# A change to a kernel

A Trainium2 kernel in raw Bass. Each change is traced through the code before it is run; then its result is given, and at the end why.

## The inputs

From the reference program:

~~~python
kernel_name = 'mk_xattn_ffn_d1_seqx_r8_95a137'
~~~

The reference program's inputs, by name, type and shape:

~~~text
x: float32 [4, 256, 128]
ctx_1024: float32 [4, 64, 128]
L0_xattn_Wq: float32 [128, 1024]
L0_xattn_Wk: float32 [128, 1024]
L0_xattn_Wv: float32 [128, 1024]
L0_xattn_Wo: float32 [1024, 128]
L0_ffn_router_w: float32 [32, 128]
L0_ffn_expert_weights: float32 [32, 128, 128]
~~~

## The kernel

This version passes the check below.

~~~python
from contextlib import ExitStack
import numpy as np
import concourse.bass as bass
from concourse import mybir
F32 = mybir.dt.float32
F32R = mybir.dt.float32r
U32 = mybir.dt.uint32
ALU = mybir.AluOpType
ACT = mybir.ActivationFunctionType
AX = mybir.AxisListType
P = 128
B, N, D = 4, 256, 128
M = 64
H, DH = 16, 64
E = 32
NT = B * N // P
TB = N // P
C = H * DH // P
BANK = 512
EB = BANK // D
EC = E // EB
EPS = 1e-5
WARM_UP = 8
SCALE = DH ** -0.5
DVE_MERGED = 1
def dve_chunks(j):
    return (2, 6, 7) if j < NT - 1 else (1, 3, 5, 7)
SUMMED_BY_PE = 2
FB = 4
ABUFS = 6
def of_k(b):
    return [("K", b, half) for half in range(2)]
def of_v(b):
    return [("V", b, half) for half in range(2)]
def of_g(b):
    return [("G", b, half, head) for half in range(2) for head in range(2)]
def of_u(b):
    return [("U", b, half) for half in range(2)]
def of_f(j, *chunks):
    return [("F", j, c) for c in chunks] if 0 <= j < NT else []
JOBS = [job for step in (
    of_k(0), of_g(0), of_v(0), of_u(0), of_k(2), of_v(2), of_u(1), of_g(2),
    of_f(0, 0, 1, 2, 3, 4, 5, 6, 7), of_u(2),
    of_f(1, 0, 1, 2, 3, 4, 5, 6, 7), of_u(3),
    *(of_f(j, 0, 1, 2, 3, 4, 5, 6, 7) for j in range(2, NT))) for job in step]
TURNS = [(j, c) for j in range(NT) for c in range(EC)]
PLACE = {job: n for n, job in enumerate(JOBS)}
FILLS = [job for job in JOBS if job[0] != "F"]
def by_act(f):
    return True
def by_dve(f):
    return f[0] == "G"
def act_fills(n):
    return sum(by_act(f) for f in FILLS[:n])
def dve_fills(n):
    return sum(by_dve(f) for f in FILLS[:n])
def filled(what, b):
    return FILLS.index((what, b // 2 * 2, 1, 1) if what == "G" else (what, b, 1)) + 1
def build(nc, x, xT, ctxT, wk, wqT, wv, wo, rwT, we, ident_d, iota_d, out):
    with ExitStack() as ctx:
        def sb(name, shape, dt=F32):
            return ctx.enter_context(nc.sbuf_tensor(name, shape, dt))
        def sem(name):
            return ctx.enter_context(nc.semaphore(name))
        x_in = sb("x_in", [P, NT, D])
        ctx_t = sb("ctx_t", [P, B, M])
        wk_sb = sb("wk_sb", [P, H * DH])
        abuf_sb = sb("abuf_sb", [P, ABUFS, BANK])
        wq_sb = sb("wq_sb", [P, C, P])
        wv_sb = sb("wv_sb", [P, H * DH])
        wo_sb = sb("wo_sb", [P, C, D])
        rw_sb = sb("rw_sb", [P, E])
        we_sb = sb("we_sb", [P, E * D])
        we_hi = sb("we_hi", [P, E * D], F32R)
        we_lo = sb("we_lo", [P, E * D], F32R)
        ident = sb("ident", [P, P])
        iota = sb("iota", [P, E])
        warm = sb("warm", [P, 1])
        zeros = sb("zeros", [P, P])
        kt = sb("kt", [P, C, B, M])
        vt_bd = sb("vt_bd", [P, C, B, 2 * M])
        g_hi = sb("g_hi", [P, B, H * M], F32R)
        g_lo = sb("g_lo", [P, B, H * M], F32R)
        u_sb = sb("u_sb", [P, B, C, D])
        wq_sum = sb("wq_sum", [P, C])
        wq_mean = sb("wq_mean", [P, C])
        xin_hi = sb("xin_hi", [P, NT, P], F32R)
        xin_lo = sb("xin_lo", [P, NT, P], F32R)
        mhalf = sb("mhalf", [P, NT])
        st1 = sb("st1", [P, NT, 6])
        mv1 = sb("mv1", [P, NT, 2])
        ve1 = sb("ve1", [P, NT])
        rstd1 = sb("rstd1", [P, NT])
        nmax = sb("nmax", [P, 2, H])
        prob = sb("prob", [P, 2, H, M])
        psum_h = sb("psum_h", [P, 2, H])
        rsum_h = sb("rsum_h", [P, 2, H])
        at = sb("at", [P, 2, C, P])
        x1 = sb("x1", [P, NT, D])
        st2 = sb("st2", [P, NT, 6])
        mv2 = sb("mv2", [P, NT, 2])
        ve2 = sb("ve2", [P, NT])
        rstd2 = sb("rstd2", [P, NT])
        shift2 = sb("shift2", [P, NT])
        xn = sb("xn", [P, 2, D])
        xt = sb("xt", [P, 2, P])
        xt_hi = sb("xt_hi", [P, 2, P], F32R)
        xt_lo = sb("xt_lo", [P, 2, P], F32R)
        lg = sb("lg", [P, 2, E])
        top8 = sb("top8", [P, 2, 8])
        ntop = sb("ntop", [P, 2, 1])
        idx8 = sb("idx8", [P, 2, 8], U32)
        places = sb("places", [P, 2, E, 2])
        m12 = sb("m12", [P, 2, E])
        es = sb("es", [P, 2, 1])
        er = sb("er", [P, 2, 1])
        wt = sb("wt", [P, 2, E])
        acc = sb("acc", [P, 2, 2, D])
        abuf = [abuf_sb[:, n, :] for n in range(ABUFS)]
        pacc = sb("pacc", [P, 2, BANK])
        pfold = sb("pfold", [P, 2 * D])
        psum2 = sb("psum2", [P, 2, D])
        o_sb = x_in
        xin_t = x1
        sim = ctx.enter_context(nc.psum_tensor("sim", [P, 2 * BANK], F32))
        attn_ps, misc_ps, *slot_ps = [
            ctx.enter_context(nc.psum_tensor(n, [P, BANK], F32))
            for n in ("attn_ps", "misc_ps", *(f"slot{n}_ps" for n in range(FB)))]
        xnT_ps = misc_ps[:, P:2 * P]
        av_ps = misc_ps[:, 2 * P:3 * P]
        logits_ps = misc_ps[:, 3 * P:3 * P + E]
        el_ps = misc_ps[:, 3 * P + E:3 * P + 2 * E]
        ld = {n: sem(f"ld_{n}") for n in ("ctx", "wk0", "wk1", "wq0", "wq1", "x0", "x1", "xT0", "xT1", "ident",
                                          "iota", "wv", "wo", "rw", "we0", "we1", "we2", "we3")}
        out_stored = sem("out_stored")
        zeroed = sem("zeroed")
        zeros_ready = sem("zeros_ready")
        fill_ready = sem("fill_ready")
        fill_act = sem("fill_act")
        fill_dve = sem("fill_dve")
        stats1 = sem("stats1")
        ve1_ready = sem("ve1_ready")
        rstd1_ready = sem("rstd1_ready")
        wq_summed = sem("wq_summed")
        wq_mean_done = sem("wq_mean_done")
        wq_ready = [sem("wq0_ready"), sem("wq1_ready")]
        xin_hi_ready = sem("xin_hi_ready")
        xin_lo_ready = sem("xin_lo_ready")
        we_hi_ready = sem("we_hi_ready")
        we_lo_ready = sem("we_lo_ready")
        sim_ready = sem("sim_ready")
        nmax_done = sem("nmax_done")
        shifted = sem("shifted")
        exp_done = sem("exp_done")
        sum_done = sem("sum_done")
        rsum_ready = sem("rsum_ready")
        norm_done = sem("norm_done")
        attnT_ready = sem("attnT_ready")
        attnT_copied = sem("attnT_copied")
        av_ready = sem("av_ready")
        x1_done = sem("x1_done")
        stats2 = sem("stats2")
        ve2_ready = sem("ve2_ready")
        rstd2_ready = sem("rstd2_ready")
        shift2_ready = sem("shift2_ready")
        xn_ready = sem("xn_ready")
        xnT_ready = sem("xnT_ready")
        xt_ready = sem("xt_ready")
        xt_hi_ready = sem("xt_hi_ready")
        xt_split = sem("xt_split")
        logits_ready = sem("logits_ready")
        logits_copied = sem("logits_copied")
        top_done = sem("top_done")
        ntop_ready = sem("ntop_ready")
        idx_done = sem("idx_done")
        places_done = sem("places_done")
        m12_done = sem("m12_done")
        el_ready = sem("el_ready")
        er_done = sem("er_done")
        w_ready = sem("w_ready")
        ffn_ready = sem("ffn_ready")
        acc_step = sem("acc_step")
        act_weighed = sem("act_weighed")
        pool_added = sem("pool_added")
        folded = sem("folded")
        banks_summed = sem("banks_summed")
        half_merged = sem("half_merged")
        acc_merged = sem("acc_merged")
        o_ready = sem("o_ready")
        block = ctx.enter_context(nc.Block())
        def in_dve(k):
            return sum(c in dve_chunks(j) for j, c in TURNS[:k])
        def banks_of_pool(j):
            return EC - len(dve_chunks(j)) - SUMMED_BY_PE * (j == NT - 1)
        def in_act(k):
            return k - in_dve(k)
        def dve_steps(j):
            return EB * in_dve(EC * j)
        def adds(j):
            return in_act(EC * j) - j
        def bank_of(job):
            return slot_ps[PLACE[job] % FB]
        def g_pair(g, job):
            _, b, half, head = job
            return g[:, b:b + 2, half * BANK:(half + 1) * BANK].rearrange("p b (c h k) -> p b c h k", c=4, h=2)[:, :, :, head, :]
        def g_bank(ps):
            return ps[:, :].rearrange("p (c b k) -> p b c k", c=4, b=2)
        def steps(first=2):
            for i in range(first, NT + 2):
                yield (i, *(0 <= i - d < NT for d in range(2)))
        @block.sync
        def _(sp):
            sp.dma_start(ctx_t[:, :, :], ctxT).then_inc(ld["ctx"], 16)
            for n in range(2):
                w = slice(n * C // 2, (n + 1) * C // 2)
                sp.dma_start(wq_sb[:, w, :], wqT[:, w, :]).then_inc(ld[f"wq{n}"], 16)
                if n == 0:
                    w = slice(H * DH // 2, H * DH)
                    sp.dma_start(wk_sb[:, w], wk[:, w]).then_inc(ld["wk1"], 16)
            sp.dma_start(xin_t[:, 0:4, :], xT[:, 0:4, :]).then_inc(ld["xT0"], 16)
            sp.dma_start(x_in[:, 0:4, :], x[:, 0:4, :]).then_inc(ld["x0"], 16)
            sp.dma_start(wv_sb[:, :], wv).then_inc(ld["wv"], 16)
            sp.dma_start(wo_sb[:, :, :], wo).then_inc(ld["wo"], 16)
            sp.dma_start(ident[:, :], ident_d).then_inc(ld["ident"], 16)
            sp.dma_start(xin_t[:, 4:8, :], xT[:, 4:8, :]).then_inc(ld["xT1"], 16)
            sp.dma_start(x_in[:, 4:8, :], x[:, 4:8, :]).then_inc(ld["x1"], 16)
            sp.dma_start(iota[:, :], iota_d).then_inc(ld["iota"], 16)
            sp.dma_start(rw_sb[:, :], rwT).then_inc(ld["rw"], 16)
            for n in range(4):
                w = slice(n * E * D // 4, (n + 1) * E * D // 4)
                sp.dma_start(we_sb[:, w], we[:, w]).then_inc(ld[f"we{n}"], 16)
            for j in range(NT):
                sp.wait_ge(o_ready, j + 1)
                sp.dma_start(out[:, j, :], o_sb[:, j, :]).then_inc(out_stored, 16)
            sp.wait_ge(out_stored, 16 * NT)
        @block.tensor
        def _(pe):
            taken = iter(JOBS)
            def take(job):
                assert next(taken) == job, job
                n = PLACE[job] - FB
                if n < 0:
                    return
                before = JOBS[n]
                if before[0] != "F":
                    f = FILLS.index(before) + 1
                    if by_act(before):
                        pe.wait_ge(fill_act, act_fills(f))
                    if by_dve(before):
                        pe.wait_ge(fill_dve, dve_fills(f))
                elif before[2] in dve_chunks(before[1]):
                    pe.wait_ge(acc_step, EB * in_dve(EC * before[1] + before[2] + 1))
                else:
                    pe.wait_ge(act_weighed, in_act(EC * before[1] + before[2] + 1))
            def fill_k(b, half):
                take(("K", b, half))
                if b == 0:
                    if half == 0:
                        pe.wait_ge(ld["ctx"], 16)
                    pe.wait_ge(ld[f"wk{half}"], 16)
                ps = bank_of(("K", b, half))
                for q in range(4):
                    c = 4 * half + q
                    mm = nc.tensor.matmul(ps[:, q * P:(q + 1) * P], wk_sb[:, c * P:(c + 1) * P], ctx_t[:, b:b + 2, :],
                                          start=True, stop=True)
                mm.then_inc(fill_ready, 1)
            def fill_g(b, half):
                take(("G", b, half, 0))
                take(("G", b, half, 1))
                k = FILLS.index(("K", b, half)) + 1
                pe.wait_ge(fill_act, act_fills(k))
                if b == 0:
                    pe.wait_ge(wq_ready[half], 1)
                for q in range(4):
                    c = 4 * half + q
                    for head in range(2):
                        rows = slice(head * DH, (head + 1) * DH)
                        mm = nc.tensor.matmul(bank_of(("G", b, half, head))[:, q * P:(q + 1) * P],
                                              wq_sb[rows, c, :], kt[rows, c, b:b + 2, :], start=True, stop=True)
                        if q == 3:
                            mm.then_inc(fill_ready, 1)
            def fill_v(b, half):
                take(("V", b, half))
                if b == 0 and half == 0:
                    pe.wait_ge(ld["wv"], 16)
                ps = bank_of(("V", b, half))
                for q in range(4):
                    c = 4 * half + q
                    mm = nc.tensor.matmul(ps[:, q * P:(q + 1) * P], wv_sb[:, c * P:(c + 1) * P], ctx_t[:, b:b + 2, :],
                                          start=True, stop=True)
                mm.then_inc(fill_ready, 1)
            def fill_u(b, half):
                take(("U", b, half))
                v = FILLS.index(("V", b // 2 * 2, half)) + 1
                pe.wait_ge(fill_act, act_fills(v))
                if b == 0:
                    pe.wait_ge(ld["wo"], 16)
                ps = bank_of(("U", b, half))
                for q in range(4):
                    c = 4 * half + q
                    mm = nc.tensor.matmul(ps[:, q * P:(q + 1) * P], vt_bd[:, c, b, :], wo_sb[:, c, :],
                                          start=True, stop=True)
                mm.then_inc(fill_ready, 1)
            def scores(i):
                b = i // TB
                if i:
                    pe.wait_ge(shifted, i)
                if i % TB == 0:
                    pe.wait_ge(fill_dve, dve_fills(filled("G", b)))
                if i % 4 == 0:
                    pe.wait_ge(xin_lo_ready, i // 4 + 1)
                for s in range(2):
                    w = slice(s * BANK, (s + 1) * BANK)
                    nc.tensor.matmul(sim[:, w], xin_hi[:, i, :], g_hi[:, b, w], start=True, stop=False)
                    nc.tensor.matmul(sim[:, w], xin_hi[:, i, :], g_lo[:, b, w], start=False, stop=False)
                    mm = nc.tensor.matmul(sim[:, w], xin_lo[:, i, :], g_hi[:, b, w], start=False, stop=True)
                mm.then_inc(sim_ready, 1)
            def turn_attn(i, half):
                if half == 0:
                    pe.wait_ge(norm_done, i + 1)
                if 2 * i + half >= 1:
                    pe.wait_ge(attnT_copied, 2 * i + half)
                for q in range(4):
                    c = 4 * half + q
                    mm = nc.tensor.transpose(attn_ps[:, q * P:(q + 1) * P],
                                             prob[:, i % 2, 2 * c:2 * c + 2, :], ident[:, :])
                mm.then_inc(attnT_ready, 1)
            def attend(i):
                pe.wait_ge(attnT_copied, 2 * i + 2)
                if i:
                    pe.wait_ge(w_ready, i)
                if i % TB == 0:
                    pe.wait_ge(fill_act, act_fills(filled("U", i // TB)))
                for c in range(C):
                    mm = nc.tensor.matmul(av_ps, at[:, i % 2, c, :], u_sb[:, i // TB, c, :],
                                          start=(c == 0), stop=(c == C - 1))
                mm.then_inc(av_ready, 1)
            def turn_xn(i):
                pe.wait_ge(xn_ready, i + 1)
                nc.tensor.transpose(xnT_ps, xn[:, i % 2, :], ident[:, :]).then_inc(xnT_ready, 1)
            def router(i):
                pe.wait_ge(xt_split, i + 1)
                if i == 0:
                    pe.wait_ge(ld["rw"], 16)
                nc.tensor.matmul(logits_ps, xt[:, i % 2, :], rw_sb[:, :], start=True, stop=True).then_inc(logits_ready, 1)
            def ffn(j, *chunks):
                if not 0 <= j < NT:
                    return
                for c in chunks:
                    take(("F", j, c))
                    if c == 0:
                        pe.wait_ge(xt_split, j + 1)
                    if j == 0 and c % 2 == 0:
                        pe.wait_ge(we_lo_ready, c // 2 + 1)
                    o = bank_of(("F", j, c))[:, :]
                    w = slice(c * BANK, (c + 1) * BANK)
                    nc.tensor.matmul(o, xt_hi[:, j % 2, :], we_hi[:, w], start=True, stop=False)
                    nc.tensor.matmul(o, xt_hi[:, j % 2, :], we_lo[:, w], start=False, stop=False)
                    nc.tensor.matmul(o, xt_lo[:, j % 2, :], we_hi[:, w], start=False,
                                     stop=True).then_inc(ffn_ready, 1)
            def sum_banks():
                for n in range(in_act(EC * NT) - SUMMED_BY_PE, in_act(EC * NT)):
                    pe.wait_ge(act_weighed, n + 1)
                    for q in range(EB):
                        mm = nc.tensor.matmul(attn_ps[:, 0:D], ident[:, :], abuf[n % len(abuf)][:, q * D:(q + 1) * D],
                                              start=(n == in_act(EC * NT) - SUMMED_BY_PE and q == 0),
                                              stop=(n == in_act(EC * NT) - 1 and q == EB - 1))
                mm.then_inc(banks_summed, 1)
            pe.wait_ge(zeros_ready, 1)
            for _ in range(WARM_UP):
                nc.tensor.matmul(slot_ps[0][:, 0:P], zeros[:, :], zeros[:, :], start=True, stop=True)
            fill_k(0, 0)
            fill_k(0, 1)
            fill_g(0, 0)
            fill_g(0, 1)
            fill_v(0, 0)
            fill_v(0, 1)
            scores(0)
            fill_u(0, 0)
            fill_u(0, 1)
            fill_k(2, 0)
            scores(1)
            fill_k(2, 1)
            fill_v(2, 0)
            fill_v(2, 1)
            turn_attn(0, 0)
            fill_u(1, 0)
            turn_attn(0, 1)
            fill_u(1, 1)
            attend(0)
            fill_g(2, 0)
            scores(2)
            fill_g(2, 1)
            turn_xn(0)
            turn_attn(1, 0)
            ffn(0, 0)
            router(0)
            turn_attn(1, 1)
            ffn(0, 1, 2)
            attend(1)
            ffn(0, 3, 4)
            turn_xn(1)
            ffn(0, 5)
            router(1)
            ffn(0, 6, 7)
            turn_attn(2, 0)
            fill_u(2, 0)
            turn_attn(2, 1)
            fill_u(2, 1)
            for i, tile0, tile1 in steps(3):
                if tile0:
                    scores(i)
                ffn(i - 2, 0)
                if tile1:
                    attend(i - 1)
                ffn(i - 2, 1, 2, 3)
                if tile1:
                    turn_xn(i - 1)
                ffn(i - 2, 4)
                if tile1:
                    router(i - 1)
                ffn(i - 2, 5, 6)
                if tile0:
                    turn_attn(i, 0)
                ffn(i - 2, 7)
                if i == 3:
                    fill_u(3, 0)
                    fill_u(3, 1)
                if tile0:
                    turn_attn(i, 1)
            sum_banks()
        @block.vector
        def _(dve):
            def mean_wq(n):
                w = slice(n * C // 2, (n + 1) * C // 2)
                dve.wait_ge(ld[f"wq{n}"], 16)
                nc.vector.tensor_reduce(wq_sum[:, w], wq_sb[:, w, :], AX.X, ALU.add).then_inc(wq_summed, 1)
                dve.wait_ge(wq_summed, n + 1)
                nc.vector.tensor_scalar(wq_mean[:, w], wq_sum[:, w], 1.0 / D, None, ALU.mult).then_inc(wq_mean_done, 1)
            def centre_wq(n):
                w = slice(n * C // 2, (n + 1) * C // 2)
                dve.wait_ge(wq_mean_done, n + 1)
                nc.vector.tensor_tensor(wq_sb[:, w, :], wq_sb[:, w, :],
                                        wq_mean[:, w].unsqueeze(2).broadcast_to([P, C // 2, D]),
                                        ALU.subtract).then_inc(wq_ready[n], 1)
            def variance_1(q):
                dve.wait_ge(ld[f"x{q}"], 16)
                for t in range(4 * q, 4 * q + 4):
                    nc.vector.bn_stats(st1[:, t, :], x_in[:, t, :]).then_inc(stats1, 1)
                for t in range(4 * q, 4 * q + 4):
                    dve.wait_ge(stats1, 4 * q + t + 1)
                    nc.vector.bn_aggr(mv1[:, t, :], st1[:, t, :]).then_inc(stats1, 1)
                dve.wait_ge(stats1, 8 * q + 8)
                nc.vector.tensor_scalar(ve1[:, 4 * q:4 * q + 4], mv1[:, 4 * q:4 * q + 4, 1], EPS, SCALE ** -2,
                                        ALU.add, ALU.mult).then_inc(ve1_ready, 1)
            def rest_x(q):
                dve.wait_ge(xin_hi_ready, q + 1)
                t = slice(4 * q, 4 * q + 4)
                nc.vector.tensor_tensor(xin_lo[:, t, :], xin_t[:, t, :], xin_hi[:, t, :].bitcast(F32),
                                        ALU.subtract).then_inc(xin_lo_ready, 1)
            def max_of(i):
                dve.wait_ge(sim_ready, i + 1)
                nc.vector.tensor_reduce(nmax[:, i % 2, :], sim[:, :].rearrange("p (h k) -> p h k", h=H),
                                        AX.X, ALU.max, negate=True).then_inc(nmax_done, 1)
            def shift(i):
                dve.wait_ge(nmax_done, i + 1)
                if i >= 2:
                    dve.wait_ge(attnT_ready, 2 * (i - 1))
                nc.vector.tensor_tensor(prob[:, i % 2, :, :], sim[:, :].rearrange("p (h k) -> p h k", h=H),
                                        nmax[:, i % 2, :].unsqueeze(2).broadcast_to([P, H, M]),
                                        ALU.add).then_inc(shifted, 1)
            def sum_of(i):
                dve.wait_ge(exp_done, i + 1)
                nc.vector.tensor_reduce(psum_h[:, i % 2, :], prob[:, i % 2, :, :], AX.X, ALU.add).then_inc(sum_done, 1)
            def sum_inverse(i):
                dve.wait_ge(sum_done, i + 1)
                if i >= 2:
                    dve.wait_ge(norm_done, i - 1)
                nc.vector.reciprocal(rsum_h[:, i % 2, :], psum_h[:, i % 2, :]).then_inc(rsum_ready, 1)
            def residual(i):
                dve.wait_ge(av_ready, i + 1)
                nc.vector.tensor_tensor(x1[:, i, :], av_ps, x_in[:, i, :], ALU.add).then_inc(x1_done, 1)
            def stats_2(i):
                dve.wait_ge(x1_done, i + 1)
                nc.vector.bn_stats(st2[:, i, :], x1[:, i, :]).then_inc(stats2, 1)
            def aggregate_2(i):
                dve.wait_ge(stats2, 2 * i + 1)
                nc.vector.bn_aggr(mv2[:, i, :], st2[:, i, :]).then_inc(stats2, 1)
            def variance_2(i):
                dve.wait_ge(stats2, 2 * i + 2)
                nc.vector.tensor_scalar(ve2[:, i:i + 1], mv2[:, i, 1:2], EPS, None, ALU.add).then_inc(ve2_ready, 1)
            def shift_2(i):
                dve.wait_ge(rstd2_ready, i + 1)
                nc.vector.tensor_scalar(shift2[:, i:i + 1], mv2[:, i, 0:1], rstd2[:, i:i + 1], -1.0,
                                        ALU.mult, ALU.mult).then_inc(shift2_ready, 1)
            def rest_xt(i):
                dve.wait_ge(xt_hi_ready, i + 1)
                if i >= 2:
                    dve.wait_ge(ffn_ready, EC * (i - 1))
                nc.vector.tensor_tensor(xt_lo[:, i % 2, :], xnT_ps, xt_hi[:, i % 2, :].bitcast(F32),
                                        ALU.subtract).then_inc(xt_split, 1)
            def top_values(i):
                dve.wait_ge(logits_copied, i + 1)
                nc.vector.max(top8[:, i % 2, :], lg[:, i % 2, :]).then_inc(top_done, 1)
            def minus_top(i):
                dve.wait_ge(top_done, i + 1)
                nc.vector.tensor_scalar(ntop[:, i % 2, :], top8[:, i % 2, 0:1], -1.0, None, ALU.mult).then_inc(ntop_ready, 1)
            def top_places(i):
                nc.vector.max_index(idx8[:, i % 2, :], top8[:, i % 2, :], lg[:, i % 2, :]).then_inc(idx_done, 1)
            def mark_places(i):
                dve.wait_ge(idx_done, i + 1)
                for n in range(2):
                    nc.vector.tensor_scalar(places[:, i % 2, :, n], iota[:, :], idx8[:, i % 2, n:n + 1], None,
                                            ALU.is_equal).then_inc(places_done, 1)
                dve.wait_ge(places_done, 2 * (i + 1))
                nc.vector.tensor_reduce(m12[:, i % 2, :], places[:, i % 2, :, :], AX.X, ALU.add).then_inc(m12_done, 1)
            def weight_scale(i):
                dve.wait_ge(el_ready, i + 1)
                nc.vector.reciprocal(er[:, i % 2, :], es[:, i % 2, :]).then_inc(er_done, 1)
            def weights(i):
                p = i % 2
                dve.wait_ge(er_done, i + 1)
                dve.wait_ge(m12_done, i + 1)
                if i >= 2:
                    dve.wait_ge(act_weighed, in_act(EC * (i - 1)))
                nc.vector.scalar_tensor_tensor(wt[:, p, :], el_ps, er[:, p, 0:1], m12[:, p, :],
                                               ALU.mult, ALU.mult).then_inc(w_ready, 1)
            def choose(i):
                top_values(i)
                minus_top(i)
                top_places(i)
                mark_places(i)
            def weigh(j, c, *quarters):
                if not 0 <= j < NT:
                    return
                k = EC * j + c
                for q in quarters:
                    n = EB * in_dve(k) + q
                    first = n - EB * in_dve(EC * j)
                    if q == 0:
                        dve.wait_ge(ffn_ready, k + 1)
                    if first == 0:
                        dve.wait_ge(w_ready, j + 1)
                        if j >= 2:
                            dve.wait_ge(acc_merged, j - 1)
                    if first >= 2:
                        dve.wait_ge(acc_step, n - 1)
                    y = bank_of(("F", j, c))[:, q * D:(q + 1) * D]
                    w = wt[:, j % 2, EB * c + q:EB * c + q + 1]
                    if first == 1:
                        ins = nc.vector.tensor_scalar(acc[:, j % 2, 1, :], y, w, None, ALU.mult)
                    else:
                        chain = acc[:, j % 2, n % 2, :]
                        before = x1[:, j, :] if first == 0 else chain
                        ins = nc.vector.scalar_tensor_tensor(chain, y, w, before, ALU.mult, ALU.add)
                    ins.then_inc(acc_step, 1)
            def merge(j):
                dve.wait_ge(folded, 2 * j + 2)
                dve.wait_ge(acc_step, dve_steps(j + 1) - 1)
                nc.vector.tensor_tensor(psum2[:, 1, :], psum2[:, 0, :], acc[:, j % 2, 0, :],
                                        ALU.add).then_inc(acc_merged, 1)
                dve.wait_ge(acc_step, dve_steps(j + 1))
                rest = acc[:, j % 2, 1, :]
                if j == NT - 1:
                    dve.wait_ge(banks_summed, 1)
                    nc.vector.tensor_tensor(pfold[:, 0:D], attn_ps[:, 0:D], rest, ALU.add).then_inc(half_merged, 1)
                    dve.wait_ge(half_merged, 1)
                    rest = pfold[:, 0:D]
                dve.wait_ge(acc_merged, j + 1)
                nc.vector.tensor_tensor(o_sb[:, j, :], psum2[:, 1, :], rest, ALU.add).then_inc(o_ready, 1)
            def fill(*job):
                what, b, half = job[:3]
                n = FILLS.index(job)
                ps = bank_of(job)
                c = slice(4 * half, 4 * half + 4)
                dve.wait_ge(fill_act, act_fills(n + 1))
                nc.vector.tensor_tensor(g_pair(g_lo, job), g_bank(ps), g_pair(g_hi, job).bitcast(F32),
                                        ALU.subtract).then_inc(fill_dve, 1)
            def round_experts(n):
                dve.wait_ge(ld[f"we{n}"], 16)
                w = slice(n * E * D // 4, (n + 1) * E * D // 4)
                nc.vector.tensor_copy(we_hi[:, w], we_sb[:, w]).then_inc(we_hi_ready, 1)
            nc.vector.memset(zeros[:, :], 0.0).then_inc(zeros_ready, 1)
            for n in range(2):
                mean_wq(n)
                centre_wq(n)
            rest_x(0)
            variance_1(0)
            for job in of_g(0):
                fill(*job)
            max_of(0)
            shift(0)
            round_experts(0)
            sum_of(0)
            sum_inverse(0)
            max_of(1)
            shift(1)
            round_experts(1)
            round_experts(2)
            variance_1(1)
            sum_of(1)
            sum_inverse(1)
            residual(0)
            stats_2(0)
            aggregate_2(0)
            variance_2(0)
            round_experts(3)
            shift_2(0)
            for job in of_g(2)[:2]:
                fill(*job)
            rest_xt(0)
            for job in of_g(2)[2:]:
                fill(*job)
            dve.wait_ge(ld["iota"], 16)
            choose(0)
            weight_scale(0)
            weights(0)
            for i, tile0, tile1 in steps():
                if tile0:
                    max_of(i)
                    shift(i)
                if tile1:
                    residual(i - 1)
                    stats_2(i - 1)
                    aggregate_2(i - 1)
                    variance_2(i - 1)
                if i > 2:
                    weigh(i - 3, 7, 2, 3)
                if tile1:
                    shift_2(i - 1)
                if tile0:
                    sum_of(i)
                    sum_inverse(i)
                if i == 3:
                    rest_x(1)
                if tile1:
                    rest_xt(i - 1)
                for c in dve_chunks(i - 2)[:-2]:
                    weigh(i - 2, c, 0, 1, 2, 3)
                if tile1:
                    choose(i - 1)
                    weight_scale(i - 1)
                    weights(i - 1)
                weigh(i - 2, dve_chunks(i - 2)[-2], 0, 1, 2, 3)
                weigh(i - 2, 7, 0, 1)
            weigh(NT - 1, 7, 2, 3)
            merge(NT - 1)
        @block.scalar
        def _(act):
            w = slice(0, H * DH // 2)
            act.dma_start(wk_sb[:, w], wk[:, w]).then_inc(ld["wk0"], 16)
            def round_x(q):
                act.wait_ge(ld[f"xT{q}"], 16)
                nc.scalar.activation(xin_hi[:, 4 * q:4 * q + 4, :], xin_t[:, 4 * q:4 * q + 4, :],
                                     ACT.Copy).then_inc(xin_hi_ready, 1)
            def exponentials(i):
                act.wait_ge(shifted, i + 1)
                act.wait_ge(rstd1_ready, i // 4 + 1)
                nc.scalar.activation(prob[:, i % 2, :, :], prob[:, i % 2, :, :], ACT.Exp,
                                     scale=rstd1[:, i:i + 1]).then_inc(exp_done, 1)
            def copy_attnT(i, half):
                act.wait_ge(attnT_ready, 2 * i + half + 1)
                if i >= 2:
                    act.wait_ge(av_ready, i - 1)
                nc.scalar.activation(at[:, i % 2, 4 * half:4 * half + 4, :],
                                     attn_ps[:, :].rearrange("p (c n) -> p c n", c=4),
                                     ACT.Copy).then_inc(attnT_copied, 1)
            def apply_norm_2(i):
                act.wait_ge(shift2_ready, i + 1)
                if i >= 2:
                    act.wait_ge(xnT_ready, i - 1)
                nc.scalar.activation(xn[:, i % 2, :], x1[:, i, :], ACT.Identity, bias=shift2[:, i:i + 1],
                                     scale=rstd2[:, i:i + 1]).then_inc(xn_ready, 1)
            def copy_xnT(i):
                act.wait_ge(xnT_ready, i + 1)
                if i >= 2:
                    act.wait_ge(xt_split, i - 1)
                    act.wait_ge(logits_ready, i - 1)
                    act.wait_ge(ffn_ready, EC * (i - 1))
                nc.scalar.activation(xt[:, i % 2, :], xnT_ps, ACT.Copy).then_inc(xt_ready, 1)
                nc.scalar.activation(xt_hi[:, i % 2, :], xnT_ps, ACT.Copy).then_inc(xt_hi_ready, 1)
            def copy_logits(i):
                act.wait_ge(logits_ready, i + 1)
                if i >= 2:
                    act.wait_ge(idx_done, i - 1)
                nc.scalar.activation(lg[:, i % 2, :], logits_ps, ACT.Copy).then_inc(logits_copied, 1)
            def router_exp(i):
                act.wait_ge(ntop_ready, i + 1)
                act.wait_ge(logits_copied, i + 1)
                if i:
                    act.wait_ge(w_ready, i)
                nc.scalar.activation(el_ps, lg[:, i % 2, :], ACT.Exp, bias=ntop[:, i % 2, 0:1],
                                     accum_out=es[:, i % 2, 0:1]).then_inc(el_ready, 1)
            def weigh(j, c, *quarters):
                if c in dve_chunks(j):
                    return
                k = EC * j + c
                n = in_act(k)
                act.wait_ge(ffn_ready, k + 1)
                act.wait_ge(w_ready, j + 1)
                if n >= len(abuf):
                    before, b = next((t, m) for t in range(NT) for m in range(EC)
                                     if in_act(EC * t) + m == n - len(abuf) and m < EC - len(dve_chunks(t)))
                    act.wait_ge(pool_added, adds(before) + max(b, 1))
                for q in quarters or range(EB):
                    e = EB * c + q
                    ins = nc.scalar.activation(abuf[n % len(abuf)][:, q * D:(q + 1) * D],
                                               bank_of(("F", j, c))[:, q * D:(q + 1) * D], ACT.Copy,
                                               scale=wt[:, j % 2, e:e + 1])
                if not quarters or quarters[-1] == EB - 1:
                    ins.then_inc(act_weighed, 1)
            def fill(*job):
                what, b, half = job[:3]
                n = FILLS.index(job)
                ps = bank_of(job)
                c = slice(4 * half, 4 * half + 4)
                if job == ("V", 0, 0):
                    act.wait_ge(zeroed, 3)
                act.wait_ge(fill_ready, n + 1)
                if what == "K":
                    ins = nc.scalar.activation(kt[:, c, b:b + 2, :], ps[:, :].rearrange("p (c b k) -> p c b k", c=4, b=2),
                                               ACT.Copy)
                elif what == "V":
                    for rows, keys in ((slice(0, M), slice(0, M)), (slice(M, P), slice(M, 2 * M))):
                        ins = nc.scalar.activation(vt_bd[rows, c, b:b + 2, keys],
                                                   ps[rows, :].rearrange("p (c b k) -> p c b k", c=4, b=2), ACT.Copy)
                elif what == "G":
                    ins = nc.scalar.activation(g_pair(g_hi, job), g_bank(ps), ACT.Copy)
                else:
                    ins = nc.scalar.activation(u_sb[:, b, c, :], ps[:, :].rearrange("p (c d) -> p c d", c=4), ACT.Copy)
                ins.then_inc(fill_act, 1)
            act.wait_ge(zeroed, 1)
            nc.scalar.activation(warm[:, :], mhalf[:, 0:1], ACT.Exp)
            fill("K", 0, 0)
            fill("K", 0, 1)
            round_x(0)
            for job in of_g(0) + of_v(0) + of_u(0):
                fill(*job)
            exponentials(0)
            fill("K", 2, 0)
            fill("K", 2, 1)
            fill("V", 2, 0)
            fill("V", 2, 1)
            copy_attnT(0, 0)
            fill("U", 1, 0)
            copy_attnT(0, 1)
            exponentials(1)
            fill("U", 1, 1)
            fill("G", 2, 0, 0)
            fill("G", 2, 0, 1)
            apply_norm_2(0)
            copy_xnT(0)
            fill("G", 2, 1, 0)
            fill("G", 2, 1, 1)
            copy_attnT(1, 0)
            copy_logits(0)
            router_exp(0)
            copy_attnT(1, 1)
            weigh(0, 0)
            exponentials(2)
            weigh(0, 1, 0, 1)
            apply_norm_2(1)
            weigh(0, 1, 2)
            copy_xnT(1)
            weigh(0, 1, 3)
            weigh(0, 3)
            copy_logits(1)
            weigh(0, 4)
            router_exp(1)
            copy_attnT(2, 0)
            weigh(0, 5)
            fill("U", 2, 0)
            copy_attnT(2, 1)
            fill("U", 2, 1)
            round_x(1)
            for i, tile0, tile1 in steps(3):
                weigh(i - 2, 0)
                if tile0:
                    exponentials(i)
                weigh(i - 2, 1, 0, 1)
                if tile1:
                    apply_norm_2(i - 1)
                weigh(i - 2, 1, 2)
                if tile1:
                    copy_xnT(i - 1)
                weigh(i - 2, 1, 3)
                weigh(i - 2, 2)
                weigh(i - 2, 3)
                if tile1:
                    copy_logits(i - 1)
                weigh(i - 2, 4)
                if tile1:
                    router_exp(i - 1)
                if tile0:
                    copy_attnT(i, 0)
                weigh(i - 2, 5)
                weigh(i - 2, 6)
                if i == 3:
                    fill("U", 3, 0)
                    fill("U", 3, 1)
                if tile0:
                    copy_attnT(i, 1)
        @block.gpsimd
        def _(pool):
            nc.gpsimd.memset(mhalf[:, :], -0.5).then_inc(zeroed, 1)
            pool.wait_ge(zeroed, 1)
            def rstd_1(q):
                pool.wait_ge(ve1_ready, q + 1)
                nc.gpsimd.tensor_tensor(rstd1[:, 4 * q:4 * q + 4], ve1[:, 4 * q:4 * q + 4], mhalf[:, 0:4],
                                        ALU.pow).then_inc(rstd1_ready, 1)
            def rest_experts(n):
                pool.wait_ge(we_hi_ready, n + 1)
                w = slice(n * E * D // 4, (n + 1) * E * D // 4)
                nc.gpsimd.tensor_tensor(we_lo[:, w], we_sb[:, w], we_hi[:, w].bitcast(F32),
                                        ALU.subtract).then_inc(we_lo_ready, 1)
            def normalise_probs(i):
                pool.wait_ge(rsum_ready, i + 1)
                nc.gpsimd.tensor_tensor(prob[:, i % 2, :, :], prob[:, i % 2, :, :],
                                        rsum_h[:, i % 2, :].unsqueeze(2).broadcast_to([P, H, M]),
                                        ALU.mult).then_inc(norm_done, 1)
            def rstd_2(i):
                pool.wait_ge(ve2_ready, i + 1)
                nc.gpsimd.tensor_tensor(rstd2[:, i:i + 1], ve2[:, i:i + 1], mhalf[:, 0:1],
                                        ALU.pow).then_inc(rstd2_ready, 1)
            def add(j, c):
                if c in dve_chunks(j):
                    return
                n = in_act(EC * j + c)
                m = n - in_act(EC * j)
                if m >= banks_of_pool(j):
                    return
                pool.wait_ge(act_weighed, n + 1)
                if m == 1:
                    before = abuf[(n - 1) % len(abuf)]
                else:
                    pool.wait_ge(pool_added, adds(j) + m - 1)
                    before = pacc[:, m % 2, :]
                nc.gpsimd.tensor_tensor(pacc[:, (m + 1) % 2, :], before, abuf[n % len(abuf)],
                                        ALU.add).then_inc(pool_added, 1)
            def fold(j):
                banks = banks_of_pool(j)
                pool.wait_ge(pool_added, adds(j) + banks - 1)
                a = pacc[:, banks % 2, :]
                nc.gpsimd.tensor_tensor(pfold[:, :], a[:, 0:2 * D], a[:, 2 * D:4 * D], ALU.add).then_inc(folded, 1)
                pool.wait_ge(folded, 2 * j + 1)
                if j > NT - DVE_MERGED:
                    pool.wait_ge(acc_merged, j)
                nc.gpsimd.tensor_tensor(psum2[:, 0, :], pfold[:, 0:D], pfold[:, D:2 * D], ALU.add).then_inc(folded, 1)
            def merge(j):
                pool.wait_ge(acc_step, dve_steps(j + 1))
                nc.gpsimd.tensor_tensor(psum2[:, 1, :], acc[:, j % 2, 0, :], acc[:, j % 2, 1, :], ALU.add).then_inc(acc_merged, 1)
                pool.wait_ge(acc_merged, j + 1)
                pool.wait_ge(folded, 2 * j + 2)
                nc.gpsimd.tensor_tensor(o_sb[:, j, :], psum2[:, 0, :], psum2[:, 1, :], ALU.add).then_inc(o_ready, 1)
            nc.gpsimd.memset(vt_bd[0:M, :, :, M:2 * M], 0.0).then_inc(zeroed, 1)
            pool.wait_ge(zeroed, 2)
            nc.gpsimd.memset(vt_bd[M:P, :, :, 0:M], 0.0).then_inc(zeroed, 1)
            pool.wait_ge(zeroed, 3)
            rstd_1(0)
            rest_experts(0)
            normalise_probs(0)
            rest_experts(1)
            rstd_2(0)
            normalise_probs(1)
            rest_experts(2)
            rstd_1(1)
            for i, tile0, tile1 in steps():
                if i > 2:
                    add(i - 3, 5)
                    fold(i - 3)
                if tile1:
                    rstd_2(i - 1)
                if 0 <= i - 3 < NT - DVE_MERGED:
                    merge(i - 3)
                if i == 2:
                    rest_experts(3)
                if tile0:
                    normalise_probs(i)
                add(i - 2, 1)
                add(i - 2, 2)
                add(i - 2, 3)
                add(i - 2, 4)
            fold(NT - 1)
_OUT = (B, N, D)
def kernel(**inputs):
    import concourse.bacc as _bacc
    from concourse.bass_utils import run_bass_kernel_spmd as _run
    a = {k: np.asarray(v) for k, v in inputs.items()}
    laid = {
        "x": a["x"].reshape(NT, P, D).transpose(1, 0, 2),
        "xT": a["x"].reshape(NT, P, D).transpose(2, 0, 1),
        "ctxT": a["ctx_1024"].transpose(2, 0, 1),
        "wk": a["L0_xattn_Wk"],
        "wqT": a["L0_xattn_Wq"].T.reshape(C, P, D).transpose(1, 0, 2),
        "wv": a["L0_xattn_Wv"],
        "wo": a["L0_xattn_Wo"].reshape(C, P, D).transpose(1, 0, 2),
        "rwT": a["L0_ffn_router_w"].T,
        "we": a["L0_ffn_expert_weights"].transpose(1, 0, 2).reshape(D, E * D),
        "ident": np.eye(P, dtype=np.float32),
        "iota": np.tile(np.arange(E, dtype=np.float32), (P, 1)),
    }
    nc = _bacc.Bacc("TRN2", target_bir_lowering=False, num_devices=1)
    arrays, args = {}, []
    for name, v in laid.items():
        v = np.ascontiguousarray(v)
        arrays[f"in_{name}"] = v
        args.append(nc.dram_tensor(f"in_{name}", v.shape, mybir.dt.from_np(v.dtype), kind="ExternalInput").ap())
    args.append(nc.dram_tensor("out_0", (P, NT, D), F32, kind="ExternalOutput").ap())
    build(nc, *args)
    r = _run(nc, [arrays], core_ids=[0])
    got = r.results[0]["out_0"]
    return got.transpose(1, 0, 2).reshape(_OUT)
~~~

## The check

Each version is built for the chip and then run in the instruction-level simulator with its race detector on. The run must end, and the outputs must be finite and agree with the reference within bounds. A version can fail by a data race, a semaphore race, a deadlock, NaN or inf, wrong values, a read of memory that it has not written, or a refusal by the build. The simulator fills memory that was never written with NaN and refuses most reads of bytes that still belong to an earlier tile.

## Change 1, to the kernel above

~~~diff
--- before.py
+++ after.py
@@ -301,20 +301,20 @@
                     mm = nc.tensor.matmul(ps[:, q * P:(q + 1) * P], vt_bd[:, c, b, :], wo_sb[:, c, :],
                                           start=True, stop=True)
                 mm.then_inc(fill_ready, 1)
-            def scores(i):
+            def scores(i, s):
                 b = i // TB
-                if i:
+                if i and s == 0:
                     pe.wait_ge(shifted, i)
-                if i % TB == 0:
+                if i % TB == 0 and s == 0:
                     pe.wait_ge(fill_dve, dve_fills(filled("G", b)))
-                if i % 4 == 0:
+                if i % 4 == 0 and s == 0:
                     pe.wait_ge(xin_lo_ready, i // 4 + 1)
-                for s in range(2):
-                    w = slice(s * BANK, (s + 1) * BANK)
-                    nc.tensor.matmul(sim[:, w], xin_hi[:, i, :], g_hi[:, b, w], start=True, stop=False)
-                    nc.tensor.matmul(sim[:, w], xin_hi[:, i, :], g_lo[:, b, w], start=False, stop=False)
-                    mm = nc.tensor.matmul(sim[:, w], xin_lo[:, i, :], g_hi[:, b, w], start=False, stop=True)
-                mm.then_inc(sim_ready, 1)
+                w = slice(s * BANK, (s + 1) * BANK)
+                nc.tensor.matmul(sim[:, w], xin_hi[:, i, :], g_hi[:, b, w], start=True, stop=False)
+                nc.tensor.matmul(sim[:, w], xin_hi[:, i, :], g_lo[:, b, w], start=False, stop=False)
+                mm = nc.tensor.matmul(sim[:, w], xin_lo[:, i, :], g_hi[:, b, w], start=False, stop=True)
+                if s == 1:
+                    mm.then_inc(sim_ready, 1)
             def turn_attn(i, half):
                 if half == 0:
                     pe.wait_ge(norm_done, i + 1)
@@ -375,11 +375,13 @@
             fill_g(0, 1)
             fill_v(0, 0)
             fill_v(0, 1)
-            scores(0)
+            scores(0, 0)
+            scores(0, 1)
             fill_u(0, 0)
             fill_u(0, 1)
             fill_k(2, 0)
-            scores(1)
+            scores(1, 0)
+            scores(1, 1)
             fill_k(2, 1)
             fill_v(2, 0)
             fill_v(2, 1)
@@ -389,7 +391,8 @@
             fill_u(1, 1)
             attend(0)
             fill_g(2, 0)
-            scores(2)
+            scores(2, 0)
+            scores(2, 1)
             fill_g(2, 1)
             turn_xn(0)
             turn_attn(1, 0)
@@ -405,11 +408,14 @@
             ffn(0, 6, 7)
             turn_attn(2, 0)
             fill_u(2, 0)
-            turn_attn(2, 1)
             fill_u(2, 1)
             for i, tile0, tile1 in steps(3):
                 if tile0:
-                    scores(i)
+                    scores(i, 0)
+                if tile1:
+                    turn_attn(i - 1, 1)
+                if tile0:
+                    scores(i, 1)
                 ffn(i - 2, 0)
                 if tile1:
                     attend(i - 1)
@@ -426,8 +432,6 @@
                 if i == 3:
                     fill_u(3, 0)
                     fill_u(3, 1)
-                if tile0:
-                    turn_attn(i, 1)
             sum_banks()
         @block.vector
         def _(dve):
@@ -624,8 +628,6 @@
                     stats_2(i - 1)
                     aggregate_2(i - 1)
                     variance_2(i - 1)
-                if i > 2:
-                    weigh(i - 3, 7, 2, 3)
                 if tile1:
                     shift_2(i - 1)
                 if tile0:
@@ -642,8 +644,7 @@
                     weight_scale(i - 1)
                     weights(i - 1)
                 weigh(i - 2, dve_chunks(i - 2)[-2], 0, 1, 2, 3)
-                weigh(i - 2, 7, 0, 1)
-            weigh(NT - 1, 7, 2, 3)
+                weigh(i - 2, 7, 0, 1, 2, 3)
             merge(NT - 1)
         @block.scalar
         def _(act):
@@ -677,8 +678,8 @@
                     act.wait_ge(xt_split, i - 1)
                     act.wait_ge(logits_ready, i - 1)
                     act.wait_ge(ffn_ready, EC * (i - 1))
+                nc.scalar.activation(xt_hi[:, i % 2, :], xnT_ps, ACT.Copy).then_inc(xt_hi_ready, 1)
                 nc.scalar.activation(xt[:, i % 2, :], xnT_ps, ACT.Copy).then_inc(xt_ready, 1)
-                nc.scalar.activation(xt_hi[:, i % 2, :], xnT_ps, ACT.Copy).then_inc(xt_hi_ready, 1)
             def copy_logits(i):
                 act.wait_ge(logits_ready, i + 1)
                 if i >= 2:
@@ -770,8 +771,8 @@
             copy_attnT(2, 0)
             weigh(0, 5)
             fill("U", 2, 0)
+            fill("U", 2, 1)
             copy_attnT(2, 1)
-            fill("U", 2, 1)
             round_x(1)
             for i, tile0, tile1 in steps(3):
                 weigh(i - 2, 0)
@@ -793,13 +794,14 @@
                     router_exp(i - 1)
                 if tile0:
                     copy_attnT(i, 0)
-                weigh(i - 2, 5)
+                weigh(i - 2, 5, 0, 1)
+                if tile0:
+                    copy_attnT(i, 1)
+                weigh(i - 2, 5, 2, 3)
                 weigh(i - 2, 6)
                 if i == 3:
                     fill("U", 3, 0)
                     fill("U", 3, 1)
-                if tile0:
-                    copy_attnT(i, 1)
         @block.gpsimd
         def _(pool):
             nc.gpsimd.memset(mhalf[:, :], -0.5).then_inc(zeroed, 1)
~~~

### Trace

1. The hunks, in order.
   - PE `scores(i, s)`: one `sim` bank per call; waits sit under `s == 0`, `sim_ready` under `s == 1`.
   - PE calls: `scores(0..2)` become adjacent pairs. `turn_attn(2, 1)` leaves the prologue. In the loop, `turn_attn(i - 1, 1)` goes between the two score halves and the trailing `turn_attn(i, 1)` is dropped. This touches `attn_ps`, `attnT_ready`, `attnT_copied`.
   - DVE: the deferred `weigh(i - 3, 7, 2, 3)` is gone; `weigh(i - 2, 7, 0, 1, 2, 3)` runs whole. This touches `acc_step`.
   - ACT `copy_xnT`: the `xt_hi` copy now precedes the `xt` copy. This touches `misc_ps`, `xt`, `xt_hi`, `xt_ready`, `xt_hi_ready`.
   - ACT prologue: `fill("U", 2, 1)` precedes `copy_attnT(2, 1)`.
   - ACT loop: `weigh(i - 2, 5)` is split in two with `copy_attnT(i, 1)` between the parts.

2. Scores split. Trip i = 0: `scores(0, 0)` takes the `fill_dve` and `xin_lo_ready` waits, and `scores(0, 1)` follows on the same queue, so the waits cover both. `sim_ready` rises once per tile, at the last matmul of bank 1. Does that cover bank 0? The Trainium skill's TensorE page states that matmuls start and complete in program order, so yes. For i = 3, `shifted >= 3` guards both banks against the reads of tile 2. Each half starts its own bank with `start=True`, and the transpose placed between them writes `attn_ps`, a different bank. This hunk holds.

3. DVE weigh. For j = 0, chunk 7 is k = 7 and `in_dve(7) = 2`, so n runs 8 to 11. Quarters 2 and 3 wait `acc_step` 9 and 10, reached by increments from quarters 0 and 1. The total is still `dve_steps(1) = 12`, and Pool's `merge(0)` waits 12. The order of chunks 2, 6, 7 is unchanged. At the last tile, chunk 7 completes before `merge(NT - 1)`. Counts hold.

4. `copy_xnT`, tile 0. The new order is `xt_hi` then `.then_inc(xt_hi_ready, 1)`, followed by `xt` then `.then_inc(xt_ready, 1)`. Who waits for `xt`? Its reader is the router: `nc.tensor.matmul(logits_ps, xt[:, i % 2, :], ...)`, behind `pe.wait_ge(xt_split, i + 1)`. `xt_split` comes from `rest_xt`, which waits `dve.wait_ge(xt_hi_ready, i + 1)`. No line waits on `xt_ready`. Before the change, the in-order ACT queue put the `xt` write ahead of the increment of `xt_hi_ready`; now it comes after.

5. Can another PE wait cover `xt` at `router(0)`? The PE instructions before it are `turn_xn(0)`, `turn_attn(1, 0)`, `ffn(0, 0)`.
   - `turn_attn(1, 0)` waits `norm_done >= 2` (Pool, fed by DVE sums and by `exponentials(1)`, which is before `copy_xnT(0)` on ACT) and `attnT_copied >= 2` (`copy_attnT(0, 1)`, also before).
   - `ffn(0, 0)`: `PLACE` is 20, so the slot's previous job is index 16, `("G", 2, 0, 0)`. The ACT fill of that job is before `apply_norm_2(0)`; its DVE fill is before `rest_xt(0)`. `we_lo_ready >= 1` comes from Pool and DVE.
   - `xt_split >= 1` descends from `xt_hi_ready` only.

   None descends from the `xt` copy. The write of `xt[:, 0, :]` by ACT and its read by PE are unordered. Execution may happen to give ACT time, as three wide matmuls stand between, but no semaphore says so.

6. The same swap affects the bank. `xnT_ps`, `logits_ps`, `el_ps` and `av_ps` all lie in `misc_ps`. After `xt_hi_ready`, DVE's `rest_xt(0)` reads `xnT_ps` while ACT's second copy reads the same columns. The Trainium skill's PSUM page says that two different engines on one bank and quadrant collide, reads against reads included. In addition, the PE router writes `logits_ps` in that bank with no order against ACT's second read. Both follow from the same swap.

7. Is it every tile? `router(1)` comes after `ffn(0, 5)`, which recycles the slot of F(0, 1) and so waits `act_weighed` for `weigh(0, 1, 3)`, which follows `copy_xnT(1)` on ACT; the `xt` read is covered there. `router(2)` follows `ffn(1, 4)`, which recycles F(1, 0); `weigh(1, 0)` precedes `copy_xnT(2)`. Uncovered again. The fault therefore stands at tile 0 and at tiles from 2 on.

8. WAR of the moved copies: the waits on `xt_split`, `logits_ready` and `ffn_ready` precede both activations, so buffer reuse two tiles later is guarded. `turn_xn(1)` needs `xn_ready >= 2`, given by `apply_norm_2(1)`, after both copies on ACT. That closes.

9. Prologue U fills. U(2, 0) and U(2, 1) are at places 28 and 29 and recycle F(0, 4) and F(0, 5), both weighed by ACT before its U fills. PE issues both U fills, then `scores(3, 0)`, then `turn_attn(2, 1)`, and ACT's `copy_attnT(2, 1)` comes after its fills. Compatible.

10. Loop at i = 3, ACT: `weigh(1, 5, 0, 1)`, `copy_attnT(3, 1)`, `weigh(1, 5, 2, 3)`, ..., `fill("U", 3, 0)`. `copy_attnT(3, 1)` waits `attnT_ready >= 8`, produced by `turn_attn(3, 1)`, which PE now issues at i = 4. What stands before it on PE? At the end of i = 3, `fill_u(3, 0)` and `fill_u(3, 1)`. Places: F(1, 0..7) are 30 to 37, U(3, 0) is 38 and U(3, 1) is 39. `take(("U", 3, 1))` looks back to place 35, F(1, 5), which is not in `dve_chunks(1) = (2, 6, 7)`. So it waits `act_weighed >= in_act(14) = 14 - 4 = 10`.

11. The tenth `act_weighed` is that of F(1, 5): tile 0 gives five, then chunks 0, 1, 3, 4, 5 of tile 1. It is raised only by `weigh(1, 5, 2, 3)`, since `quarters[-1] == EB - 1` is false for `(0, 1)`. That instruction sits behind `copy_attnT(3, 1)`. PE waits for ACT's tenth, and ACT waits for PE's eighth transpose: a cycle on every schedule.

12. Other trips of that loop: for i = 4, `turn_attn(4, 1)` at i = 5 is preceded by `ffn(2, 7)`, which recycles F(2, 3), weighed before the split. No cycle there. At i = 8, `turn_attn(7, 1)` is issued by `tile1`, and `sum_banks` reuses `attn_ps` only after later weighs. Only i = 3 closes the ring.

13. Weighing. There are two faults. The unordered `xt` accesses are met at `router(0)`, before the loop; the cycle of steps 10 and 11 comes at i = 3, much later. Both are independent of timing in the sense that no semaphore supplies the missing order and none breaks the cycle. With the race detector on, the earlier one should be reported first: PE's read of `xt`, or the shared `misc_ps` bank, against ACT's second copy. If that were missed, the run would hang.

Verdict before the run: it fails with a data race (chance of passing: 2 in 100).

### Result

The version failed with a data race.

~~~text
PsumBankConflict: PSUM bank conflict (core 0): DVE READ(misc_ps) and the earlier Activation READ(misc_ps) both use PSUM bank 3, partitions 0-31, and nothing orders them: the earlier instruction is Activation instruction #32 and engine DVE is only synchronized with Activation instructions through #31.
Prior Instruction I-1455 : ACT Activation out=[dt.float32@xt_set:[[256, 128], [1, 128]]] in=[dt.float32@misc_ps_set+128:[[512, 128], [1, 128]], 0, 1, 0] func=ActivationFunctionType.Copy  update:S[xt_ready]++1
Current Instruction I-877 : DVE TensorTensor wait:S[xt_hi_ready]>=1 out=[dt.float32r@xt_lo_set:[[256, 128], [1, 128]]] in=[dt.float32@misc_ps_set+128:[[512, 128], [1, 128]], dt.float32@xt_hi_set:[[256, 128], [1, 128]]] op=AluOpType.subtract  update:S[xt_split]++1
~~~

## Trying a fix

Steps 4 and 6 found the reported fault: Activation instruction #32 (I-1455, the `xt` copy) and DVE's I-877 in `rest_xt` both read `misc_ps`, bank 3, while `xt_hi_ready` orders DVE only through #31. `rest_xt` must also wait for `xt_ready`. Steps 10 and 11's ring needs the U(3) fills after `turn_attn(3, 1)`.

~~~diff
--- before.py
+++ after.py
@@ -417,4 +417,7 @@
                 if tile0:
                     scores(i, 1)
+                if i == 4:
+                    fill_u(3, 0)
+                    fill_u(3, 1)
                 ffn(i - 2, 0)
                 if tile1:
@@ -430,7 +433,4 @@
                     turn_attn(i, 0)
                 ffn(i - 2, 7)
-                if i == 3:
-                    fill_u(3, 0)
-                    fill_u(3, 1)
             sum_banks()
         @block.vector
@@ -500,4 +500,5 @@
             def rest_xt(i):
                 dve.wait_ge(xt_hi_ready, i + 1)
+                dve.wait_ge(xt_ready, i + 1)
                 if i >= 2:
                     dve.wait_ge(ffn_ready, EC * (i - 1))
~~~

`xt_split` now follows both ACT copies, so the DVE read and the PE router come after them. PE issues `turn_attn(3, 1)` before `fill_u(3, 1)` waits for `act_weighed` 10, so ACT can pass `copy_attnT(3, 1)` and raise it. The order in `JOBS` stays F(1, 7), U(3, 0), U(3, 1), F(2, 0), and no count changes. The remaining risk is an order lost through the other moved calls; the recounted waits show none, so a pass is likely. Chance of passing: 90 in 100.

The patched version passed the check.

The pass confirms that the patched version has no reported race and ends; it was not run on a chip. The `xt_ready` wait cures the bank fault. The overlap of `rest_xt` with the `xt` copy that it takes away is the fault itself, and `rest_xt` again follows both copies, as it did before the change. Moving the U fills was not tested alone, so that hunk is not proven. "needs the U(3) fills after `turn_attn(3, 1)`" is too wide: `fill_u(3, 0)` waits `act_weighed` 9, reached before `copy_attnT(3, 1)`. Only `fill_u(3, 1)` closed the ring.

## Why change 1 failed

The deciding rule comes from the message and the Trainium skill's PSUM page: two engines' accesses to one bank and quadrant with no order between them conflict, reads against reads included. Before the change, `xt_hi_ready` rode on the last of the two copies, so the wait for it in `rest_xt` covered both. After the change it rides on the first, and no other wait of DVE covers the second.

A run on a chip could go wrong too: that page measures ScalarE-read with VectorE-read as `PSUM_COLLISION`, with readers mostly getting wrong data when they overlap.

The trace in hindsight. The trace's verdict of a data race was right. Steps 4 and 6 decided it.

Step 7 is false in "The fault therefore stands at tile 0 and at tiles from 2 on": that holds for the router's `xt` read, but `rest_xt(1)` waits only for `xt_hi_ready` >= 2, so step 6's conflict stands at tile 1 too.

Step 13 places the `xt` accesses at `router(0)`, which is right for `xt`, but it does not say where the bank conflict of step 6 is met. `rest_xt(0)` meets that earlier, since the router waits for `xt_split`.

The cycle of steps 10 and 11 recounts correctly (10 and 8), but no run reached it. What step 11 calls "PE's eighth transpose" is the eighth rise of `attnT_ready`; each rise follows four transposes.

To carry over. When two copies on one engine are swapped and only one increment is waited on, check that it still sits on the last access that the waiting engine can conflict with, or that another wait covers that access. Check this for the source PSUM bank (reads included) as well as for the destinations.
